# A change to a kernel

A Trainium2 kernel in raw Bass. Each change is traced through the code before it is run; then its result is given, and at the end why.

## The kernel

This version passes the check below.

~~~python
from contextlib import ExitStack
import concourse.bass as bass
import numpy as np
from concourse import mybir
F32 = mybir.dt.float32
F32R = mybir.dt.float32r
BF16 = mybir.dt.bfloat16
I32 = mybir.dt.int32
ALU = mybir.AluOpType
ACT = mybir.ActivationFunctionType
AX_X = mybir.AxisListType.X
P = 128
BATCH = 512
FIELDS = 39
D = 16
MAPS = 128
PARTS = 3
PF = PARTS * FIELDS
GROUPS = BATCH // P
CB = 32
CHUNKS = BATCH // CB
PER_GROUP = P // CB
N = CB * D
SHIFTS = (FIELDS + 1) // 2
PER_TILE = 3
T0 = -(-SHIFTS // PER_TILE)
FI, GJ = 10, 4
PAIR, LONE, WHOLE = (0, 1), 2, 3
CUTS = len(PAIR) + 1
FIRST_ORDER = (LONE, *PAIR, WHOLE)
AHEAD = 2
FQ, GQ = P // 32, P // GJ
SB = 8
SUBS = CB // SB
FG = FIELDS + 1
H1, H2 = 512, 256
HALF = BATCH // 2
FIRST_GATHERS = 12
ITEMS0 = T0 + 1 + AHEAD
ITEMS = T0 + 1 + FI
def tile_rows(t):
    return FIELDS * min(PER_TILE, SHIFTS - PER_TILE * t)
def build_program(nc, a):
    w1_rows = a["L0_rec_f1"].rearrange("(f q j) m -> f q (j m)", f=FIELDS, j=GJ)
    w2_rows = a["L0_rec_f2"].rearrange("(f g) m -> g f m", f=FIELDS)
    x1_dram = nc.dram_tensor("x1_dram", [CHUNKS, MAPS, N], F32, kind="Internal").ap()
    with ExitStack() as ctx:
        def sb(name, shape, dt=F32):
            return ctx.enter_context(nc.sbuf_tensor(name, shape, dt))
        def bank(name, shape, dt=F32):
            return ctx.enter_context(nc.psum_tensor(name, shape, dt))
        def sem(name):
            return ctx.enter_context(nc.semaphore(name))
        sel_field = sb("sel_field", [PF, FI, P], BF16)
        sel_shift = sb("sel_shift", [PF, T0 + 1, PER_TILE * FIELDS], BF16)
        sel_sum = sb("sel_sum", [PF, FIELDS], BF16)
        ident_b = sb("ident_b", [P, P], BF16)
        ident = sb("ident", [P, P])
        mask = sb("mask", [P, SB])
        w0 = sb("w0", [PER_TILE * FIELDS, T0, MAPS])
        w1_hi = sb("w1_hi", [P, FI, CUTS, MAPS], F32R)
        w1_lo = sb("w1_lo", [P, FI, CUTS, MAPS], F32R)
        w1_whole = sb("w1_whole", [P, FI, MAPS])
        w2 = sb("w2", [P, FIELDS, MAPS])
        ids = sb("ids_sb", [P, GROUPS, FIELDS], I32)
        ids_now = sb("ids_now", [P, FIELDS], I32)
        emb = sb("emb", [P, FIELDS, D])
        emb_parts = sb("emb_parts", [P, D, PF], BF16)
        x0_parts = sb("x0_parts", [PF, CHUNKS * SUBS, D, SB], BF16)
        x0_thrice = sb("x0_thrice", [PER_TILE * FIELDS, N])
        z0 = sb("z0", [PER_TILE * FIELDS, 2, N])
        x1 = sb("x1", [MAPS, N])
        x1_pat = sb("x1_pat", [P, 2, GJ, N])
        z1 = sb("z1", [P, 2, GJ - 1, N])
        z1_hi = sb("z1_hi", [P, 2, CUTS, N], F32R)
        z1_lo = sb("z1_lo", [P, 2, CUTS, N], F32R)
        x2 = sb("x2", [MAPS, SUBS, D * SB])
        x2_t = sb("x2_t", [P, SUBS, MAPS])
        x0_diag = sb("x0_diag", [P, SUBS, SB, FG])
        g_sum = sb("g_sum", [MAPS, FG, HALF + CB])
        out0 = sb("out0", [MAPS, BATCH])
        out1 = sb("out1", [MAPS, BATCH])
        out2 = sb("out2", [MAPS, BATCH])
        dense = sb("dense_sb", [P, GROUPS, D])
        bias1 = sb("bias1", [P, H1 // P])
        bias2 = sb("bias2", [P, H2 // P])
        wt3 = sb("wt3", [P, H2 // P])
        wt1 = x1_pat[:, 0, 0:3, :]
        wt1_dense = x1_pat[0:D, 0, 3, :]
        wt2 = x1_pat[:, 1, 0:2, :].rearrange("p a (k n) -> p (a k) n", k=2)
        z1_flat = z1[:, :, :, :].rearrange("p a j n -> p (a j) n")
        h1 = z1_flat[:, 0:H1 // P, :]
        h2 = z1_flat[:, H1 // P:H1 // P + H2 // P, :]
        dense_t = x1[0:D, :]
        y = x2[0:1, :, :].rearrange("o s n -> o (s n)")
        g_flat = g_sum[:, :, :].rearrange("g f b -> g (f b)")
        w1_raw = g_flat[:, 0:FI * GJ * MAPS].rearrange("p (f j m) -> p f j m", f=FI, j=GJ)
        w0_mirror = g_flat[0:PER_TILE * FIELDS, FI * GJ * MAPS:FI * GJ * MAPS + T0 * MAPS].rearrange(
            "p (t m) -> p t m", t=T0)
        x1_choice = x2[:, :, :].rearrange("p j (o q) -> p j o q", o=FQ)
        pat = bank("pat", [P, 2, N])
        acc1 = bank("acc1", [MAPS, N])
        acc0 = bank("acc0", [MAPS, N])
        z1_lone = bank("z1_lone", [P, 2, N])
        misc = bank("misc", [P, 2, N])
        turned = misc[:, 0, :]
        sums = misc[:, 1, 0:SB * FG]
        tail_sums = [sums, z1_lone[:, 1, 0:SB * FG]]
        x0_t = turned[:, 0:SUBS * FIELDS].rearrange("p (s f) -> p s f", s=SUBS)
        x2t_ps = turned.rearrange("p (s m) -> p s m", s=SUBS)
        parts_t = misc[:, :, :].bitcast(BF16).rearrange("p a (d b) -> p (a d) b", b=P)
        h1_bank = [pat[:, 0, :], pat[:, 1, :], acc0[:], z1_lone[:, 0, :]]
        h2_bank = [misc[:, 0, :], misc[:, 1, :]]
        x1_first_bank = [acc1[:], misc[:, 0, :], misc[:, 1, :], z1_lone[:, 1, :]]
        y_bank = z1_lone[0:1, 1, :]
        consts_in = sem("consts_in")
        w0_in = sem("w0_in")
        w1_in = sem("w1_in")
        w2_in = sem("w2_in")
        dense_in = sem("dense_in")
        wt1_in = sem("wt1_in")
        wt2_in = sem("wt2_in")
        small_in = sem("small_in")
        ids_in = sem("ids_in")
        ids_staged = sem("ids_staged")
        gathered = sem("gathered")
        split_step = sem("split_step")
        parts_turned = sem("parts_turned")
        parts_kept = sem("parts_kept")
        w0_ready = sem("w0_ready")
        w1_pad = sem("w1_pad")
        w1_hi_ready = sem("w1_hi_ready")
        w1_lo_ready = sem("w1_lo_ready")
        w1_whole_ready = sem("w1_whole_ready")
        mask_set = sem("mask_set")
        dense_turned = sem("dense_turned")
        dense_kept = sem("dense_kept")
        pat_ready = sem("pat_ready")
        thrice_ready = sem("thrice_ready")
        z0_ready = sem("z0_ready")
        l0_step = sem("l0_step")
        x1_ready = sem("x1_ready")
        choice_ready = sem("choice_ready")
        x1_first_made = sem("x1_first_made")
        x1_first_kept = sem("x1_first_kept")
        x1_stored = sem("x1_stored")
        x1_pat_in = sem("x1_pat_in")
        out0_ready = sem("out0_ready")
        z1_ready = sem("z1_ready")
        lone_ready = sem("lone_ready")
        pair_hi_ready = sem("pair_hi_ready")
        pair_lo_ready = sem("pair_lo_ready")
        lone_hi_ready = sem("lone_hi_ready")
        lone_lo_ready = sem("lone_lo_ready")
        whole_step = sem("whole_step")
        pair_high_step = sem("pair_high_step")
        pair_step = sem("pair_step")
        l1_step = sem("l1_step")
        x2_ready = sem("x2_ready")
        x2_turned = sem("x2_turned")
        x2t_ready = sem("x2t_ready")
        x0t_ready = sem("x0t_ready")
        diag_ready = sem("diag_ready")
        g_ready = sem("g_ready")
        g_kept = sem("g_kept")
        out2_done = sem("out2_done")
        out2_ready = sem("out2_ready")
        out1_ready = sem("out1_ready")
        h1_done = sem("h1_done")
        h1_ready = sem("h1_ready")
        h2_done = sem("h2_done")
        h2_ready = sem("h2_ready")
        y_done = sem("y_done")
        y_ready = sem("y_ready")
        y_out = sem("y_out")
        def at_least(eng, s, value):
            if not isinstance(value, int) or value > 0:
                eng.wait_ge(s, value)
        def is_first(c):
            return isinstance(c, int) and c == 0
        def over_chunks(eng, body, halfway):
            body(0, False, 1, 0, None)
            body(1, False, 1, 0, None)
            with eng.Fori(0, GROUPS - 2) as t:
                body(t * PER_GROUP + 2, False, t + 1, 0, t + 1)
                with eng.Fori(1, PER_GROUP) as q:
                    body(t * PER_GROUP + q + 2, False, t + 2, 0, None)
            halfway()
            body(CHUNKS - PER_GROUP - 2, False, GROUPS - 1, -HALF, GROUPS - 1)
            with eng.Fori(CHUNKS - PER_GROUP - 1, CHUNKS - 2) as c:
                body(c, False, GROUPS, -HALF, None)
            body(CHUNKS - 2, False, GROUPS, -HALF, None)
            body(CHUNKS - 1, True, GROUPS, -HALF, None)
        def shifts(i):
            return [0] if i == 0 else [t for t in (2 * i - 1, 2 * i) if t < T0]
        def order(last):
            fields = [("field", i + AHEAD) for i in range(FI - AHEAD if last else FI)]
            if last:
                return fields
            found = []
            for i, field in enumerate(fields):
                found.append(field)
                if i == 0:
                    found.append(("thrice", 0))
                found += [("shift", t) for t in shifts(i)]
            return found
        def pattern_ready(eng, c, last, what):
            n = order(last).index(what)
            at_least(eng, pat_ready, c * ITEMS + ITEMS0 + n + 1)
            return n % 2
        block = ctx.enter_context(nc.Block())
        @block.sync
        def _(sp):
            sp.dma_start(ids[:], a["ids"].rearrange("(t p) f -> p t f", p=P)).then_inc(ids_in, 16)
            for dst, name in ((ident_b, "ident_b"), (sel_shift, "sel_shift"), (sel_field, "sel_field"),
                              (sel_sum, "sel_sum"), (ident, "ident"), (mask, "mask")):
                sp.dma_start(dst[:], a[name]).then_inc(consts_in, 16)
            sp.dma_start(w0[:], a["w0_upper"]).then_inc(w0_in, 16)
            sp.dma_start(w0_mirror, a["w0_lower"]).then_inc(w0_in, 16)
            sp.dma_start(dense[:], a["dense_ctx"].rearrange("(t p) d -> p t d", p=P)).then_inc(dense_in, 16)
            for fq in range(FQ):
                fields = min(FI, FIELDS - FI * fq)
                sp.dma_start(w1_raw[32 * fq:32 * fq + 32, 0:fields, :, :].rearrange("p f j m -> p f (j m)"),
                             w1_rows[FI * fq:FI * fq + fields, :, :].rearrange("f q n -> q f n")).then_inc(w1_in, 16)
            sp.dma_start(w2[:], w2_rows).then_inc(w2_in, 16)
            with nc.allow_non_contiguous_dma(reason="a few hundred words"):
                sp.dma_start(bias1[:], a["b_top1"].rearrange("(k p) -> p k", p=P)).then_inc(small_in, 16)
                sp.dma_start(bias2[:], a["b_top2"].rearrange("(k p) -> p k", p=P)).then_inc(small_in, 16)
                sp.dma_start(wt3[:], a["W_top3"].rearrange("(k p) o -> p (k o)", p=P)).then_inc(small_in, 16)
            def spread(c):
                at_least(sp, x1_ready, c + 1)
                sp.dma_start(x1_dram[c], x1[:]).then_inc(x1_stored, 16)
                at_least(sp, x1_stored, 16 * c)
                if not (isinstance(c, int) and c == 1):
                    at_least(sp, z1_ready, FI * c - FI)
                for fq in range(FQ):
                    sp.dma_start(x1_pat[32 * fq:32 * fq + 32, c % 2, :, :].rearrange("q j n -> q (j n)"),
                                 x1_dram[c].rearrange("(q j) n -> q (j n)", j=GJ)).then_inc(x1_pat_in, 16)
            spread(1)
            with sp.Fori(2, CHUNKS) as c:
                spread(c)
            sp.wait_ge(z1_ready, FI * (CHUNKS - 1))
            sp.dma_start(wt1, a["W_top1"][0:3 * MAPS, :].rearrange("(k p) n -> p k n", p=P)).then_inc(wt1_in, 16)
            sp.dma_start(wt1_dense, a["W_top1"][3 * MAPS:3 * MAPS + D, :]).then_inc(wt1_in, 16)
            sp.wait_ge(z1_ready, FI * CHUNKS)
            sp.dma_start(wt2, a["W_top2"].rearrange("(k p) n -> p k n", p=P)).then_inc(wt2_in, 16)
            sp.wait_ge(y_ready, 1)
            sp.dma_start(a["out"].rearrange("b o -> o b"), y).then_inc(y_out, 16)
            sp.wait_ge(y_out, 16)
        @block.gpsimd
        def _(pool):
            def stage_ids(t):
                if not is_first(t):
                    pool.wait_ge(gathered, t * (16 * FIELDS))
                pool.tensor_copy(ids_now[:], ids[:, bass.ds(t, 1), :].rearrange("p o f -> p (o f)")).then_inc(ids_staged, 1)
                at_least(pool, ids_staged, t + 1)
                at_least(pool, split_step, t * 4)
            def gather(fields):
                for f in fields:
                    pool.indirect_dma_start(
                        out=emb[:, f, :], out_offset=None, in_=a[f"tbl_{f}"][:, :],
                        in_offset=bass.IndirectOffsetOnAxis(ap=ids_now[:, f:f + 1], axis=0),
                    ).then_inc(gathered, 16)
            def cut_pair(c, i):
                at_least(pool, pair_hi_ready, c * FI + i + 1)
                if not (is_first(c) and i < 2):
                    at_least(pool, pair_step, c * FI + (i - 1))
                pool.tensor_tensor(z1_lo[:, i % 2, 0:2, :], z1[:, i % 2, 0:2, :],
                                   z1_hi[:, i % 2, 0:2, :].bitcast(F32), ALU.subtract).then_inc(pair_lo_ready, 1)
            def body(c, last, fields):
                for i in range(FI):
                    if i + AHEAD < FI:
                        cut_pair(c, i + AHEAD)
                    elif not last:
                        cut_pair(c + 1, i + AHEAD - FI)
                    share = 3 if i < 4 else 1
                    gather(fields[:share])
                    fields = fields[share:]
            def part_of(fields, q, n):
                size = -(-len(fields) // n)
                return fields[size * q:size * q + size]
            pool.wait_ge(ids_in, 16)
            stage_ids(0)
            gather(range(FIELDS))
            pool.wait_ge(w1_hi_ready, 1)
            pool.tensor_tensor(w1_lo[:], w1_raw[:, :, 0:CUTS, :], w1_hi[:].bitcast(F32),
                               ALU.subtract).then_inc(w1_lo_ready, 1)
            stage_ids(1)
            gather(range(FIRST_GATHERS))
            for i in range(AHEAD):
                cut_pair(0, i)
            for c in range(2):
                body(c, False, part_of(range(FIRST_GATHERS, FIELDS), c, 2))
            with pool.Fori(0, GROUPS - 2) as t:
                body(t * PER_GROUP + 2, False, [])
                stage_ids(t + 2)
                for q in range(1, PER_GROUP):
                    body(t * PER_GROUP + q + 2, False, part_of(range(FIELDS), q - 1, PER_GROUP - 1))
            with pool.Fori(CHUNKS - PER_GROUP - 2, CHUNKS - 2) as c:
                body(c, False, [])
            body(CHUNKS - 2, False, [])
            body(CHUNKS - 1, True, [])
        @block.vector
        def _(dve):
            def cut_embeddings(t, k):
                value = emb[:, :, :].rearrange("p f d -> p d f")
                part = [emb_parts[:, :, FIELDS * j:FIELDS * j + FIELDS] for j in range(PARTS)]
                if k == 0:
                    at_least(dve, gathered, t * (16 * FIELDS) + 16 * FIELDS)
                    at_least(dve, parts_turned, t)
                    dve.tensor_copy(part[0], value).then_inc(split_step, 1)
                elif k == 1:
                    at_least(dve, split_step, t * 4 + 1)
                    dve.tensor_tensor(value, value, part[0], ALU.subtract).then_inc(split_step, 1)
                elif k == 2:
                    at_least(dve, split_step, t * 4 + 2)
                    dve.tensor_copy(part[1], value).then_inc(split_step, 1)
                else:
                    at_least(dve, split_step, t * 4 + 3)
                    dve.tensor_tensor(part[2], value, part[1], ALU.subtract).then_inc(split_step, 1)
            dve.memset(w1_raw[32 * (FQ - 1):P, FI - 1, :, :], 0.0).then_inc(w1_pad, 1)
            dve.wait_ge(consts_in, 96)
            dve.tensor_copy(x0_diag[:, :, :, FIELDS], mask[:].rearrange("p (o b) -> p o b", o=1)
                            .to_broadcast([P, SUBS, SB])).then_inc(mask_set, 1)
            for j in range(GJ):
                dve.tensor_copy(x1_choice[:, j, :, :], ident[:].rearrange("p (o q j) -> p j o q", o=1, j=GJ)[:, j, :, :]
                                .to_broadcast([P, FQ, GQ])).then_inc(choice_ready, 1)
            dve.wait_ge(w0_in, 32)
            dve.tensor_tensor(w0[:], w0[:], w0_mirror, ALU.add).then_inc(w0_ready, 1)
            for k in range(4):
                cut_embeddings(0, k)
            def products0(c, t, bank_of):
                rows = tile_rows(t)
                if t == 0:
                    at_least(dve, thrice_ready, c + 1)
                if not (isinstance(c, int) and c == 0 and t < 2):
                    at_least(dve, l0_step, c * T0 + max(t - 1, 0))
                dve.tensor_tensor(z0[0:rows, t % 2, :], pat[0:rows, bank_of, :], x0_thrice[0:rows, :],
                                  ALU.mult).then_inc(z0_ready, 1)
            def products1(c, i, bank_of):
                early = is_first(c) and i < 2
                first = i == 0 and is_first(c)
                if first:
                    dve.wait_ge(x1_first_kept, 1)
                elif i == 0:
                    at_least(dve, x1_pat_in, c * (16 * FQ))
                if not early:
                    at_least(dve, lone_lo_ready, c * FI + (i - 1))
                dve.tensor_tensor(z1_lone[:, i % 2, :], pat[:, bank_of, :], x1_pat[:, c % 2, LONE, :],
                                  ALU.mult).then_inc(lone_ready, 1)
                if not early:
                    at_least(dve, pair_lo_ready, c * FI + (i - 1))
                    at_least(dve, whole_step, c * FI + (i - 1))
                if first:
                    dve.wait_ge(x1_first_kept, 1 + len(PAIR))
                dve.tensor_tensor(z1[:, i % 2, 0:2, :], pat[:, bank_of:bank_of + 1, :].to_broadcast([P, 2, N]),
                                  x1_pat[:, c % 2, 0:2, :], ALU.mult)
                if first:
                    dve.wait_ge(x1_first_kept, GJ)
                dve.tensor_tensor(z1[:, i % 2, 2, :], pat[:, bank_of, :], x1_pat[:, c % 2, WHOLE, :],
                                  ALU.mult).then_inc(z1_ready, 1)
            def cut_lone(c, i):
                at_least(dve, lone_hi_ready, c * FI + i + 1)
                if not (is_first(c) and i < 2):
                    at_least(dve, l1_step, c * FI + (i - 1))
                dve.tensor_tensor(z1_lo[:, i % 2, LONE, :], z1_lone[:, i % 2, :],
                                  z1_hi[:, i % 2, LONE, :].bitcast(F32), ALU.subtract).then_inc(lone_lo_ready, 1)
            def sum_x1(c):
                at_least(dve, x1_ready, c + 1)
                dve.tensor_reduce(out0[:, bass.ds(c * CB, CB)].rearrange("m (s b) -> m s b", s=SUBS),
                                  x1[:].rearrange("m (s d b) -> m s b d", s=SUBS, d=D),
                                  AX_X, ALU.add).then_inc(out0_ready, 1)
            def diagonal(c, s):
                if s == 0:
                    at_least(dve, x0t_ready, c + 1)
                    at_least(dve, g_ready, c * SUBS)
                dve.tensor_tensor(
                    x0_diag[:, s, :, 0:FIELDS], x0_t[:, s:s + 1, :].to_broadcast([P, SB, FIELDS]),
                    mask[:].rearrange("p (b o) -> p b o", o=1).to_broadcast([P, SB, FIELDS]),
                    ALU.mult).then_inc(diag_ready, 1)
            for t in range(T0):
                dve.wait_ge(pat_ready, t + 2)
                products0(0, t, (t + 1) % 2)
            for i in range(AHEAD):
                dve.wait_ge(pat_ready, T0 + 2 + i)
                products1(0, i, (T0 + 1 + i) % 2)
            sum_x1(0)
            cut_lone(0, 0)
            def body(c, last, groups, place, group):
                for i in range(FI):
                    if not is_first(c):
                        for s in range(SUBS) if i == 4 else []:
                            diagonal(c - 1, s)
                    if i + AHEAD < FI:
                        products1(c, i + AHEAD, pattern_ready(dve, c, last, ("field", i + AHEAD)))
                    elif not last:
                        products1(c + 1, i + AHEAD - FI, pattern_ready(dve, c, last, ("field", i + AHEAD)))
                    if i + 1 < FI:
                        cut_lone(c, i + 1)
                    elif not last:
                        cut_lone(c + 1, 0)
                    if not last:
                        for t in shifts(i):
                            products0(c + 1, t, pattern_ready(dve, c, last, ("shift", t)))
                    if group is not None and 1 <= i < 5:
                        cut_embeddings(group, i - 1)
                    if i == 6 and not last:
                        sum_x1(c + 1)
            over_chunks(dve, body, lambda: None)
            for s in range(SUBS):
                diagonal(CHUNKS - 1, s)
            dve.wait_ge(dense_turned, 1)
            dve.wait_ge(x1_stored, 16 * (CHUNKS - 1))
            dve.wait_ge(out0_ready, CHUNKS)
            dve.tensor_copy(dense_t, pat[0:D, 0, :]).then_inc(dense_kept, 1)
        @block.scalar
        def _(act):
            def keep_parts(t):
                at_least(act, parts_turned, t + 1)
                act.copy(x0_parts[:, bass.ds(t * (PER_GROUP * SUBS), PER_GROUP * SUBS), :, :],
                         parts_t[0:PF, :, :].rearrange("r d (s b) -> r s d b", b=SB)).then_inc(parts_kept, 1)
            def keep_thrice(c, bank_of):
                at_least(act, z0_ready, c * T0)
                act.copy(x0_thrice[:], pat[0:PER_TILE * FIELDS, bank_of, :]).then_inc(thrice_ready, 1)
            def keep_x1(c):
                at_least(act, l0_step, c * T0 + T0)
                at_least(act, x1_stored, c * 16 - 16)
                at_least(act, out0_ready, c)
                act.copy(x1[:], acc0[:]).then_inc(x1_ready, 1)
            def keep_x2(c):
                at_least(act, l1_step, c * FI + FI)
                at_least(act, x2_turned, c)
                act.copy(x2[:], acc1[:].rearrange("m (s n) -> m s n", s=SUBS)).then_inc(x2_ready, 1)
            def keep_x2_t(c):
                at_least(act, x2_turned, c + 1)
                at_least(act, g_ready, c * SUBS)
                act.copy(x2_t[:], x2t_ps).then_inc(x2t_ready, 1)
            def keep_g(c, s, place, bank_of=sums):
                at_least(act, g_ready, c * SUBS + s + 1)
                act.copy(g_sum[:, :, bass.ds(c * CB + (s * SB + place), SB)],
                         bank_of.rearrange("g (b f) -> g f b", b=SB)).then_inc(g_kept, 1)
            def high_pair(c, i):
                at_least(act, z1_ready, c * FI + i + 1)
                if not (is_first(c) and i < 2):
                    at_least(act, pair_high_step, c * FI + (i - 1))
                    at_least(act, pair_lo_ready, c * FI + (i - 1))
                act.copy(z1_hi[:, i % 2, 0:2, :], z1[:, i % 2, 0:2, :]).then_inc(pair_hi_ready, 1)
            def high_lone(c, i):
                at_least(act, lone_ready, c * FI + i + 1)
                if not (is_first(c) and i < 2):
                    at_least(act, l1_step, c * FI + (i - 1))
                act.copy(z1_hi[:, i % 2, LONE, :], z1_lone[:, i % 2, :]).then_inc(lone_hi_ready, 1)
            act.wait_ge(w1_in, 16 * FQ)
            act.wait_ge(w1_pad, 1)
            act.copy(w1_hi[:], w1_raw[:, :, 0:CUTS, :]).then_inc(w1_hi_ready, 1)
            act.copy(w1_whole[:], w1_raw[:, :, WHOLE, :]).then_inc(w1_whole_ready, 1)
            keep_parts(0)
            act.wait_ge(pat_ready, 1)
            keep_thrice(0, 0)
            keep_x1(0)
            for n, j in enumerate(FIRST_ORDER):
                act.wait_ge(x1_first_made, n + 1)
                act.copy(x1_pat[:, 0, j, :], x1_first_bank[n]).then_inc(x1_first_kept, 1)
            high_lone(0, 0)
            for i in range(AHEAD):
                high_pair(0, i)
            def body(c, last, groups, place, group):
                for i in range(FI):
                    if i == 0 and not last:
                        keep_thrice(c + 1, pattern_ready(act, c, last, ("thrice", 0)))
                    if i + 1 < FI:
                        high_lone(c, i + 1)
                    elif not last:
                        high_lone(c + 1, 0)
                    if i == FI - 1:
                        keep_x2(c)
                    if i + AHEAD < FI:
                        high_pair(c, i + AHEAD)
                    elif not last:
                        high_pair(c + 1, i + AHEAD - FI)
                    if i == 4 and not is_first(c):
                        keep_x2_t(c - 1)
                    if i == 4 and not last:
                        keep_x1(c + 1)
                    if i == 5 and group is not None:
                        keep_parts(group)
                    if i - 6 in range(SUBS) and not is_first(c):
                        keep_g(c - 1, i - 6, place)
            def halfway():
                act.copy(out1[:, 0:HALF], g_sum[:, FIELDS, 0:HALF]).then_inc(out1_ready, 1)
                act.wait_ge(out1_ready, 1)
                act.wait_ge(out2_done, 1)
                act.copy(out2[:, 0:HALF], acc0[:, 0:HALF]).then_inc(out2_ready, 1)
            over_chunks(act, body, halfway)
            keep_x2_t(CHUNKS - 1)
            for s in range(SUBS):
                keep_g(CHUNKS - 1, s, -HALF, tail_sums[s % 2])
            act.wait_ge(g_kept, CHUNKS * SUBS)
            act.copy(out1[:, HALF + CB:BATCH], g_sum[:, FIELDS, CB:HALF]).then_inc(out1_ready, 1)
            act.copy(out1[:, HALF:HALF + CB], g_sum[:, FIELDS, HALF:HALF + CB]).then_inc(out1_ready, 1)
            act.wait_ge(out2_done, 2)
            act.copy(out2[:, HALF + CB:BATCH], acc1[:, 0:HALF - CB]).then_inc(out2_ready, 1)
            act.copy(out2[:, HALF:HALF + CB], acc1[:, HALF - CB:HALF]).then_inc(out2_ready, 1)
            act.wait_ge(small_in, 48)
            for m in range(H1 // P):
                act.wait_ge(h1_done, m + 1)
                act.activation(h1[:, m, :], h1_bank[m], ACT.Relu, bias=bias1[:, m:m + 1]).then_inc(h1_ready, 1)
            for m in range(H2 // P):
                act.wait_ge(h2_done, m + 1)
                act.activation(h2[:, m, :], h2_bank[m], ACT.Relu, bias=bias2[:, m:m + 1]).then_inc(h2_ready, 1)
            act.wait_ge(y_done, 1)
            act.copy(y, y_bank).then_inc(y_ready, 1)
        @block.tensor
        def _(pe):
            def turn_parts(t):
                at_least(pe, split_step, t * 4 + 4)
                if not is_first(t):
                    at_least(pe, g_kept, t * (PER_GROUP * SUBS) - (PER_GROUP - 1) * SUBS)
                    at_least(pe, x2t_ready, t * PER_GROUP - (PER_GROUP - 2))
                for d in range(D):
                    last = pe.transpose(parts_t[0:PF, d, :], emb_parts[:, d, :], ident_b[:])
                last.then_inc(parts_turned, 1)
            def parts(c):
                return x0_parts[:, bass.ds(c * SUBS, SUBS), :, :].rearrange("r s d b -> r (s d b)")
            def pattern(sel, c, bank_of):
                pe.matmul(pat[0:sel.shape[1], bank_of, :], sel, parts(c), start=True, stop=True).then_inc(pat_ready, 1)
            def body_pattern(c, last, what):
                n = order(last).index(what)
                if n >= 2:
                    before, k = order(last)[n - 2]
                    if before == "field":
                        at_least(pe, z1_ready, c * FI + k + 1)
                    elif before == "thrice":
                        at_least(pe, thrice_ready, c + 2)
                    else:
                        at_least(pe, z0_ready, c * T0 + (T0 + k + 1))
                else:
                    at_least(pe, z1_ready, c * FI + n + 1)
                kind, k = what
                if kind == "field":
                    pattern(sel_field[:, k % FI, :], c + k // FI, n % 2)
                elif kind == "thrice":
                    pattern(sel_shift[:, T0, :], c + 1, n % 2)
                else:
                    pattern(sel_shift[:, k, 0:tile_rows(k)], c + 1, n % 2)
            def layer0(c, t, halves=0):
                at_least(pe, z0_ready, c * T0 + t + 1)
                if t == 0:
                    at_least(pe, x1_ready, c)
                    if halves:
                        at_least(pe, out2_ready, halves)
                rows = tile_rows(t)
                pe.matmul(acc0[:], w0[0:rows, t, :], z0[0:rows, t % 2, :],
                          start=(t == 0), stop=(t == T0 - 1)).then_inc(l0_step, 1)
            def layer1_whole(c, i):
                at_least(pe, z1_ready, c * FI + i + 1)
                if i == 0:
                    at_least(pe, x2_ready, c)
                pe.matmul(acc1[:], w1_whole[:, i, :], z1[:, i % 2, 2, :],
                          start=(i == 0), stop=False).then_inc(whole_step, 1)
            def layer1_high(i, j):
                pe.matmul(acc1[:], w1_hi[:, i, j, :], z1_hi[:, i % 2, j, :], start=False, stop=False)
                return pe.matmul(acc1[:], w1_lo[:, i, j, :], z1_hi[:, i % 2, j, :], start=False, stop=False)
            def layer1_low(i, j, stop=False):
                return pe.matmul(acc1[:], w1_hi[:, i, j, :], z1_lo[:, i % 2, j, :], start=False, stop=stop)
            def layer1_pair_high(c, i, j):
                if j == PAIR[0]:
                    at_least(pe, pair_hi_ready, c * FI + i + 1)
                last = layer1_high(i, j)
                if j == PAIR[-1]:
                    last.then_inc(pair_high_step, 1)
            def layer1_pair_low(c, i):
                at_least(pe, pair_lo_ready, c * FI + i + 1)
                for j in PAIR:
                    last = layer1_low(i, j)
                last.then_inc(pair_step, 1)
            def layer1_lone(c, i):
                at_least(pe, lone_hi_ready, c * FI + i + 1)
                layer1_high(i, LONE)
                at_least(pe, lone_lo_ready, c * FI + i + 1)
                layer1_low(i, LONE, stop=(i == FI - 1)).then_inc(l1_step, 1)
            def turn_x0(c):
                at_least(pe, x2t_ready, c)
                for s in range(SUBS):
                    last = pe.matmul(x0_t[:, s, :],
                                     x0_parts[:, bass.ds(c * SUBS + s, 1), :, :].rearrange("r o d b -> r (o d b)"),
                                     sel_sum[:], start=True, stop=True)
                last.then_inc(x0t_ready, 1)
            def turn_x2(c):
                at_least(pe, x2_ready, c + 1)
                at_least(pe, diag_ready, c * SUBS + SUBS)
                for s in range(SUBS):
                    last = pe.transpose(x2t_ps[:, s, :], x2[:, s, :], ident[:])
                last.then_inc(x2_turned, 1)
            def sum_products(c, s, kept, into):
                if s == 0:
                    at_least(pe, x2t_ready, c + 1)
                at_least(pe, g_kept, kept)
                pe.matmul(into, x2_t[:, s, :],
                          x0_diag[:, s, :, :].rearrange("p b f -> p (b f)"), start=True, stop=True).then_inc(g_ready, 1)
            def layer2(acc, first):
                for f in range(FIELDS):
                    last = pe.matmul(acc[:, 0:HALF], w2[:, f, :], g_sum[:, f, first:first + HALF],
                                     start=(f == 0), stop=(f == FIELDS - 1))
                last.then_inc(out2_done, 1)
            pe.wait_ge(consts_in, 96)
            pe.wait_ge(mask_set, 1)
            turn_parts(0)
            pe.wait_ge(parts_kept, 1)
            pattern(sel_shift[:, T0, :], 0, 0)
            pe.wait_ge(w0_ready, 1)
            for t in range(T0):
                if t == 1:
                    pe.wait_ge(thrice_ready, 1)
                elif t >= 2:
                    pe.wait_ge(z0_ready, t - 1)
                pattern(sel_shift[:, t, 0:tile_rows(t)], 0, (t + 1) % 2)
                if t >= 1:
                    layer0(0, t - 1)
            for i in range(AHEAD):
                pe.wait_ge(z0_ready, T0 - 1 + i)
                if i == 0:
                    pattern(sel_field[:, i, :], 0, (T0 + 1 + i) % 2)
                    layer0(0, T0 - 1)
                else:
                    pattern(sel_field[:, i, :], 0, (T0 + 1 + i) % 2)
            pe.wait_ge(choice_ready, GJ)
            pe.wait_ge(x1_ready, 1)
            for n, j in enumerate(FIRST_ORDER):
                pe.matmul(x1_first_bank[n], x1_choice[:, j, :, :].rearrange("p o q -> p (o q)"), x1[:], start=True, stop=True).then_inc(x1_first_made, 1)
            pe.wait_ge(w1_whole_ready, 1)
            pe.wait_ge(w1_hi_ready, 1)
            pe.wait_ge(w1_lo_ready, 1)
            def body(c, last, groups, place, group):
                for i in range(FI):
                    if i + AHEAD < FI or not last:
                        body_pattern(c, last, ("field", i + AHEAD))
                    if i == 0:
                        at_least(pe, parts_kept, groups)
                        if not last:
                            body_pattern(c, last, ("thrice", 0))
                        if not is_first(c):
                            turn_x0(c - 1)
                    layer1_whole(c, i)
                    now = [] if last else shifts(i)
                    before = [] if last or i == 0 else shifts(i - 1)
                    for t in before:
                        layer0(c + 1, t, halves=1 if place else 0)
                    layer1_pair_high(c, i, PAIR[0])
                    if len(now) == 2:
                        body_pattern(c, last, ("shift", now[0]))
                    layer1_pair_high(c, i, PAIR[1])
                    layer1_pair_low(c, i)
                    if i == 5 and group is not None:
                        turn_parts(group)
                    if len(now) == 2:
                        body_pattern(c, last, ("shift", now[1]))
                    layer1_lone(c, i)
                    if len(now) == 1:
                        body_pattern(c, last, ("shift", now[0]))
                    if i == 4 and not is_first(c):
                        turn_x2(c - 1)
                    if i - 6 in range(SUBS) and not is_first(c):
                        if i == 6 and group is not None:
                            at_least(pe, parts_kept, group + 1)
                        sum_products(c - 1, i - 6, (c - 1) * SUBS + (i - 6), sums)
            def halfway():
                pe.wait_ge(w2_in, 16)
                pe.wait_ge(g_kept, CHUNKS // 2 * SUBS)
                layer2(acc0, 0)
            over_chunks(pe, body, halfway)
            turn_x0(CHUNKS - 1)
            pe.wait_ge(dense_in, 16)
            for t in range(GROUPS):
                last = pe.transpose(pat[0:D, 0, P * t:P * t + P], dense[:, t, :], ident[:])
            last.then_inc(dense_turned, 1)
            pe.wait_ge(wt1_in, 32)
            pe.wait_ge(out0_ready, CHUNKS)
            def top1_out0(m):
                pe.matmul(h1_bank[m], wt1[:, 0, P * m:P * m + P], out0[:], start=True, stop=False)
            def top1_dense(m):
                pe.matmul(h1_bank[m], wt1_dense[:, P * m:P * m + P], dense_t, start=False, stop=False)
            for m in range(1, H1 // P):
                top1_out0(m)
            turn_x2(CHUNKS - 1)
            pe.wait_ge(dense_kept, 1)
            top1_dense(1)
            top1_dense(2)
            before = (CHUNKS - 1) * SUBS
            sum_products(CHUNKS - 1, 0, before, tail_sums[0])
            sum_products(CHUNKS - 1, 1, before, tail_sums[1])
            top1_out0(0)
            sum_products(CHUNKS - 1, 2, before + 1, tail_sums[0])
            top1_dense(0)
            sum_products(CHUNKS - 1, 3, before + 2, tail_sums[1])
            top1_dense(3)
            pe.wait_ge(g_kept, CHUNKS * SUBS)
            layer2(acc1, CB)
            pe.wait_ge(out1_ready, 3)
            for m in range(H1 // P):
                pe.matmul(h1_bank[m], wt1[:, 1, P * m:P * m + P], out1[:], start=False, stop=False)
            pe.wait_ge(out2_ready, 3)
            for m in range(H1 // P):
                pe.matmul(h1_bank[m], wt1[:, 2, P * m:P * m + P], out2[:], start=False, stop=True).then_inc(h1_done, 1)
            pe.wait_ge(wt2_in, 16)
            for k in range(H1 // P):
                pe.wait_ge(h1_ready, k + 1)
                for m in range(H2 // P):
                    mm = pe.matmul(h2_bank[m], wt2[:, k, P * m:P * m + P], h1[:, k, :],
                                   start=(k == 0), stop=(k == H1 // P - 1))
                    if k == H1 // P - 1:
                        mm.then_inc(h2_done, 1)
            pe.wait_ge(small_in, 48)
            for k in range(H2 // P):
                pe.wait_ge(h2_ready, k + 1)
                last = pe.matmul(y_bank, wt3[:, k:k + 1], h2[:, k, :], start=(k == 0), stop=(k == H2 // P - 1))
            last.then_inc(y_done, 1)
def selectors():
    field = np.zeros((PARTS, FIELDS, FI, P), np.float32)
    for i in range(FI):
        for row in range(P):
            f = FI * (row // GQ) + i
            if f < FIELDS:
                field[:, f, i, row] = 1
    shift = np.zeros((PARTS, FIELDS, T0 + 1, PER_TILE, FIELDS), np.float32)
    for g in range(FIELDS):
        for u in range(PER_TILE):
            shift[:, g, T0, u, g] = 1
            for t in range(T0):
                shift[:, (g + PER_TILE * t + u) % FIELDS, t, u, g] = 1
    total = np.zeros((PARTS, FIELDS, FIELDS), np.float32)
    total[:, np.arange(FIELDS), np.arange(FIELDS)] = 1
    return (field.reshape(PF, FI, P), shift.reshape(PF, T0 + 1, PER_TILE * FIELDS), total.reshape(PF, FIELDS))
def shift_rows():
    upper = np.full((PER_TILE * FIELDS, T0), -1)
    lower = np.full((PER_TILE * FIELDS, T0), -1)
    for s in range(SHIFTS):
        for g in range(FIELDS):
            row, t, h = FIELDS * (s % PER_TILE) + g, s // PER_TILE, (g + s) % FIELDS
            upper[row, t] = g * FIELDS + h
            if s:
                lower[row, t] = h * FIELDS + g
    return upper, lower
def kernel(**inputs):
    import concourse.bacc as bacc
    import ml_dtypes
    from concourse.bass_utils import run_bass_kernel_spmd
    arrays = {name: np.ascontiguousarray(value) for name, value in inputs.items()}
    bf16 = np.dtype(ml_dtypes.bfloat16)
    field, shift, total = selectors()
    arrays["sel_field"], arrays["sel_shift"], arrays["sel_sum"] = field.astype(bf16), shift.astype(bf16), total.astype(bf16)
    arrays["ident"] = np.eye(P, dtype=np.float32)
    arrays["ident_b"] = np.eye(P, dtype=np.float32).astype(bf16)
    arrays["mask"] = np.tile(np.eye(SB, dtype=np.float32), (P // SB, 1))
    w0_rows = arrays.pop("L0_rec_f0")
    for name, rows in zip(("w0_upper", "w0_lower"), shift_rows()):
        laid = np.zeros((*rows.shape, MAPS), w0_rows.dtype)
        laid[rows >= 0] = w0_rows[rows[rows >= 0]]
        arrays[name] = laid
    nc = bacc.Bacc("TRN2", target_bir_lowering=False, num_devices=1)
    a = {name: nc.dram_tensor(f"in_{name}", value.shape, mybir.dt.from_np(value.dtype), kind="ExternalInput").ap()
         for name, value in arrays.items()}
    a["out"] = nc.dram_tensor("out_y", (BATCH, 1), F32, kind="ExternalOutput").ap()
    build_program(nc, a)
    result = run_bass_kernel_spmd(nc, [{f"in_{name}": value for name, value in arrays.items()}], core_ids=[0])
    return result.results[0]["out_y"]
~~~

## The check

Each version is built for the chip and then run in the instruction-level simulator with its race detector on. The run must end, and the outputs must be finite and agree with the reference within bounds. A version can fail by a data race, a semaphore race, a deadlock, NaN or inf, wrong values, a read of memory that it has not written, or a refusal by the build. The simulator fills memory that was never written with NaN and refuses most reads of bytes that still belong to an earlier tile.

## Change 1, to the kernel above

~~~diff
--- before.py
+++ after.py
@@ -38,11 +38,27 @@
 FIRST_GATHERS = 12
 ITEMS0 = T0 + 1 + AHEAD
 ITEMS = T0 + 1 + FI
+SMALL_ROWS = 10 * P
+def fold(rows):
+    parts = max(n for n in range(1, P + 1) if rows % n == 0)
+    return parts, rows // parts
+def runs(fields):
+    found = []
+    for n, f in enumerate(fields):
+        if found and found[-1][1] + found[-1][2] == f:
+            found[-1] = (*found[-1][:2], found[-1][2] + 1)
+        else:
+            found.append((n, f, 1))
+    return found
 def tile_rows(t):
     return FIELDS * min(PER_TILE, SHIFTS - PER_TILE * t)
 def build_program(nc, a):
     w1_rows = a["L0_rec_f1"].rearrange("(f q j) m -> f q (j m)", f=FIELDS, j=GJ)
     w2_rows = a["L0_rec_f2"].rearrange("(f g) m -> g f m", f=FIELDS)
+    small = [f for f in range(FIELDS) if fold(a[f"tbl_{f}"].shape[0])[1] <= SMALL_ROWS // P]
+    large = [f for f in range(FIELDS) if f not in small]
+    folds = [fold(a[f"tbl_{f}"].shape[0]) for f in small]
+    place_of = [D * sum(k for _, k in folds[:n]) for n in range(len(small))]
     x1_dram = nc.dram_tensor("x1_dram", [CHUNKS, MAPS, N], F32, kind="Internal").ap()
     with ExitStack() as ctx:
         def sb(name, shape, dt=F32):
@@ -57,6 +73,7 @@
         ident_b = sb("ident_b", [P, P], BF16)
         ident = sb("ident", [P, P])
         mask = sb("mask", [P, SB])
+        row_numbers = {k: sb(f"row_numbers_{k}_sb", [P, k]) for k in sorted({k for _, k in folds})}
         w0 = sb("w0", [PER_TILE * FIELDS, T0, MAPS])
         w1_hi = sb("w1_hi", [P, FI, CUTS, MAPS], F32R)
         w1_lo = sb("w1_lo", [P, FI, CUTS, MAPS], F32R)
@@ -98,6 +115,10 @@
         w0_mirror = g_flat[0:PER_TILE * FIELDS, FI * GJ * MAPS:FI * GJ * MAPS + T0 * MAPS].rearrange(
             "p (t m) -> p t m", t=T0)
         x1_choice = x2[:, :, :].rearrange("p j (o q) -> p j o q", o=FQ)
+        tables = z1[:, :, :, :].rearrange("p a j n -> p (a j n)")
+        one_hot = x1_pat[:, :, :, :].rearrange("p a j n -> p (a j n)")[:, 0:3 * SMALL_ROWS].rearrange(
+            "p (n k s) -> p n k s", n=3, s=P)
+        small_ids = x1[:, 0:FIELDS]
         pat = bank("pat", [P, 2, N])
         acc1 = bank("acc1", [MAPS, N])
         acc0 = bank("acc0", [MAPS, N])
@@ -111,6 +132,15 @@
         parts_t = misc[:, :, :].bitcast(BF16).rearrange("p a (d b) -> p (a d) b", b=P)
         h1_bank = [pat[:, 0, :], pat[:, 1, :], acc0[:], z1_lone[:, 0, :]]
         h2_bank = [misc[:, 0, :], misc[:, 1, :]]
+        ids_bank = [pat[:, n // 4, P * (n % 4):P * (n % 4) + P] for n in range(8)] + \
+                   [z1_lone[:, n // 4, P * (n % 4):P * (n % 4) + P] for n in range(8)] + \
+                   [acc1[:, P * n:P * n + P] for n in range(4)]
+        small_halves = [small[:len(small) // 2], small[len(small) // 2:]]
+        chosen_half = [acc0, misc[:, 1, :]]
+        def chosen(n, count=1):
+            h = int(n >= len(small_halves[0]))
+            n -= h * len(small_halves[0])
+            return chosen_half[h][:, D * n:D * (n + count)]
         x1_first_bank = [acc1[:], misc[:, 0, :], misc[:, 1, :], z1_lone[:, 1, :]]
         y_bank = z1_lone[0:1, 1, :]
         consts_in = sem("consts_in")
@@ -122,7 +152,16 @@
         wt2_in = sem("wt2_in")
         small_in = sem("small_in")
         ids_in = sem("ids_in")
+        ident_in = sem("ident_in")
         ids_staged = sem("ids_staged")
+        rows_in = sem("rows_in")
+        tables_in = sem("tables_in")
+        small_ids_ready = sem("small_ids_ready")
+        ids_spread = sem("ids_spread")
+        one_hot_ready = sem("one_hot_ready")
+        chosen_ready = sem("chosen_ready")
+        chosen_kept = sem("chosen_kept")
+        first_parts_kept = sem("first_parts_kept")
         gathered = sem("gathered")
         split_step = sem("split_step")
         parts_turned = sem("parts_turned")
@@ -212,8 +251,11 @@
         @block.sync
         def _(sp):
             sp.dma_start(ids[:], a["ids"].rearrange("(t p) f -> p t f", p=P)).then_inc(ids_in, 16)
+            sp.dma_start(ident[:], a["ident"]).then_inc(ident_in, 16)
+            for k, numbers in row_numbers.items():
+                sp.dma_start(numbers[:], a[f"row_numbers_{k}"]).then_inc(rows_in, 16)
             for dst, name in ((ident_b, "ident_b"), (sel_shift, "sel_shift"), (sel_field, "sel_field"),
-                              (sel_sum, "sel_sum"), (ident, "ident"), (mask, "mask")):
+                              (sel_sum, "sel_sum"), (mask, "mask")):
                 sp.dma_start(dst[:], a[name]).then_inc(consts_in, 16)
             sp.dma_start(w0[:], a["w0_upper"]).then_inc(w0_in, 16)
             sp.dma_start(w0_mirror, a["w0_lower"]).then_inc(w0_in, 16)
@@ -251,7 +293,7 @@
         def _(pool):
             def stage_ids(t):
                 if not is_first(t):
-                    pool.wait_ge(gathered, t * (16 * FIELDS))
+                    pool.wait_ge(gathered, t * (16 * FIELDS) - 16 * len(small))
                 pool.tensor_copy(ids_now[:], ids[:, bass.ds(t, 1), :].rearrange("p o f -> p (o f)")).then_inc(ids_staged, 1)
                 at_least(pool, ids_staged, t + 1)
                 at_least(pool, split_step, t * 4)
@@ -281,7 +323,7 @@
                 return fields[size * q:size * q + size]
             pool.wait_ge(ids_in, 16)
             stage_ids(0)
-            gather(range(FIELDS))
+            gather(large)
             pool.wait_ge(w1_hi_ready, 1)
             pool.tensor_tensor(w1_lo[:], w1_raw[:, :, 0:CUTS, :], w1_hi[:].bitcast(F32),
                                ALU.subtract).then_inc(w1_lo_ready, 1)
@@ -306,7 +348,7 @@
                 value = emb[:, :, :].rearrange("p f d -> p d f")
                 part = [emb_parts[:, :, FIELDS * j:FIELDS * j + FIELDS] for j in range(PARTS)]
                 if k == 0:
-                    at_least(dve, gathered, t * (16 * FIELDS) + 16 * FIELDS)
+                    at_least(dve, gathered, t * (16 * FIELDS) + 16 * len(large))
                     at_least(dve, parts_turned, t)
                     dve.tensor_copy(part[0], value).then_inc(split_step, 1)
                 elif k == 1:
@@ -319,7 +361,19 @@
                     at_least(dve, split_step, t * 4 + 3)
                     dve.tensor_tensor(part[2], value, part[1], ALU.subtract).then_inc(split_step, 1)
             dve.memset(w1_raw[32 * (FQ - 1):P, FI - 1, :, :], 0.0).then_inc(w1_pad, 1)
-            dve.wait_ge(consts_in, 96)
+            dve.wait_ge(ids_in, 16)
+            dve.tensor_copy(small_ids, ids[:, 0, :]).then_inc(small_ids_ready, 1)
+            dve.wait_ge(rows_in, 16 * len(row_numbers))
+            for n, (used, k) in enumerate(folds):
+                dve.wait_ge(ids_spread, min(4 * (n // 4) + 4, len(small)))
+                if n >= 3:
+                    dve.wait_ge(chosen_ready, n - 2)
+                dve.tensor_tensor(
+                    one_hot[0:used, n % 3, 0:k, :],
+                    ids_bank[n][0:used, :].rearrange("p (o s) -> p o s", o=1).to_broadcast([used, k, P]),
+                    row_numbers[k][0:used, :].rearrange("p (k o) -> p k o", o=1).to_broadcast([used, k, P]),
+                    ALU.is_equal).then_inc(one_hot_ready, 1)
+            dve.wait_ge(consts_in, 80)
             dve.tensor_copy(x0_diag[:, :, :, FIELDS], mask[:].rearrange("p (o b) -> p o b", o=1)
                             .to_broadcast([P, SUBS, SB])).then_inc(mask_set, 1)
             for j in range(GJ):
@@ -327,6 +381,7 @@
                                 .to_broadcast([P, FQ, GQ])).then_inc(choice_ready, 1)
             dve.wait_ge(w0_in, 32)
             dve.tensor_tensor(w0[:], w0[:], w0_mirror, ALU.add).then_inc(w0_ready, 1)
+            dve.wait_ge(chosen_kept, sum(len(runs(fields)) for fields in small_halves))
             for k in range(4):
                 cut_embeddings(0, k)
             def products0(c, t, bank_of):
@@ -450,13 +505,27 @@
                 if not (is_first(c) and i < 2):
                     at_least(act, l1_step, c * FI + (i - 1))
                 act.copy(z1_hi[:, i % 2, LONE, :], z1_lone[:, i % 2, :]).then_inc(lone_hi_ready, 1)
+            for f, (used, k), place in zip(small, folds, place_of):
+                act.dma_start(tables[0:used, place:place + k * D],
+                              a[f"tbl_{f}"].rearrange("(p k) d -> p (k d)", p=used)).then_inc(tables_in, 16)
             act.wait_ge(w1_in, 16 * FQ)
             act.wait_ge(w1_pad, 1)
             act.copy(w1_hi[:], w1_raw[:, :, 0:CUTS, :]).then_inc(w1_hi_ready, 1)
             act.copy(w1_whole[:], w1_raw[:, :, WHOLE, :]).then_inc(w1_whole_ready, 1)
-            keep_parts(0)
+            done = 0
+            for fields in small_halves:
+                act.wait_ge(chosen_ready, done + len(fields))
+                for n, f, count in runs(fields):
+                    act.copy(emb[:, f:f + count, :].rearrange("p f d -> p (f d)"),
+                             chosen(done + n, count)).then_inc(chosen_kept, 1)
+                done += len(fields)
+            act.wait_ge(parts_turned, 1)
+            act.copy(x0_parts[:, 0:SUBS, :, :],
+                     parts_t[0:PF, :, 0:CB].rearrange("r d (s b) -> r s d b", b=SB)).then_inc(first_parts_kept, 1)
             act.wait_ge(pat_ready, 1)
             keep_thrice(0, 0)
+            act.copy(x0_parts[:, SUBS:PER_GROUP * SUBS, :, :],
+                     parts_t[0:PF, :, CB:P].rearrange("r d (s b) -> r s d b", b=SB)).then_inc(parts_kept, 1)
             keep_x1(0)
             for n, j in enumerate(FIRST_ORDER):
                 act.wait_ge(x1_first_made, n + 1)
@@ -603,10 +672,22 @@
                     last = pe.matmul(acc[:, 0:HALF], w2[:, f, :], g_sum[:, f, first:first + HALF],
                                      start=(f == 0), stop=(f == FIELDS - 1))
                 last.then_inc(out2_done, 1)
-            pe.wait_ge(consts_in, 96)
-            pe.wait_ge(mask_set, 1)
+            pe.wait_ge(ident_in, 16)
+            pe.wait_ge(small_ids_ready, 1)
+            for n, f in enumerate(small):
+                pe.matmul(ids_bank[n], small_ids[:, f:f + 1].to_broadcast([P, P]), ident[:],
+                          start=True, stop=True).then_inc(ids_spread, 1)
+            pe.wait_ge(tables_in, 16 * len(small))
+            for n, (used, k) in enumerate(folds):
+                pe.wait_ge(one_hot_ready, n + 1)
+                for j in range(k):
+                    place = place_of[n] + D * j
+                    last = pe.matmul(chosen(n), one_hot[0:used, n % 3, j, :],
+                                     tables[0:used, place:place + D], start=(j == 0), stop=(j == k - 1))
+                last.then_inc(chosen_ready, 1)
+            pe.wait_ge(consts_in, 80)
             turn_parts(0)
-            pe.wait_ge(parts_kept, 1)
+            pe.wait_ge(first_parts_kept, 1)
             pattern(sel_shift[:, T0, :], 0, 0)
             pe.wait_ge(w0_ready, 1)
             for t in range(T0):
@@ -625,6 +706,7 @@
                 else:
                     pattern(sel_field[:, i, :], 0, (T0 + 1 + i) % 2)
             pe.wait_ge(choice_ready, GJ)
+            pe.wait_ge(parts_kept, 1)
             pe.wait_ge(x1_ready, 1)
             for n, j in enumerate(FIRST_ORDER):
                 pe.matmul(x1_first_bank[n], x1_choice[:, j, :, :].rearrange("p o q -> p (o q)"), x1[:], start=True, stop=True).then_inc(x1_first_made, 1)
@@ -752,6 +834,9 @@
     arrays["ident"] = np.eye(P, dtype=np.float32)
     arrays["ident_b"] = np.eye(P, dtype=np.float32).astype(bf16)
     arrays["mask"] = np.tile(np.eye(SB, dtype=np.float32), (P // SB, 1))
+    for k in {fold(len(arrays[f"tbl_{f}"]))[1] for f in range(FIELDS)}:
+        if k <= SMALL_ROWS // P:
+            arrays[f"row_numbers_{k}"] = np.arange(P * k, dtype=np.float32).reshape(P, k)
     w0_rows = arrays.pop("L0_rec_f0")
     for name, rows in zip(("w0_upper", "w0_lower"), shift_rows()):
         laid = np.zeros((*rows.shape, MAPS), w0_rows.dtype)
~~~

### Trace

1. Hunks in order.
- Helpers `fold`, `runs`; lists `small`, `large`, `folds`, `place_of`.
- New SBUF `row_numbers_k`; views `tables` (over `z1`), `one_hot` (over `x1_pat`), `small_ids` (over `x1`).
- PSUM views `ids_bank` (over `pat`, `z1_lone`, `acc1`) and `chosen_half` (over `acc0`, `misc[:, 1]`); new semaphores.
- SP: `ident` moves to `ident_in`, row numbers are loaded, `consts_in` totals 80.
- Pool: group 0 gathers only `large`; the `gathered` thresholds shrink.
- DVE: id cast, one-hots, a wait on `chosen_kept`.
- ACT: table DMAs, copies into `emb`, the first parts copy split in two.
- PE: id spreading, selection matmuls, loss of the `mask_set` wait, moved `parts_kept` wait.
- Host: `row_numbers_k` arrays.

2. Counts of constants. Five DMAs remain in the loop (`ident_b`, three selectors, `mask`), so 5 x 16 = 80 matches both waits. DVE still reads `ident` for `x1_choice` but never waits on `ident_in`. Is that ordered? DVE earlier passes `dve.wait_ge(ids_spread, ...)`, which PE increments only after `pe.wait_ge(ident_in, 16)`. The order is transitive as long as `small` is not empty.

3. Removed `pe.wait_ge(mask_set, 1)`. The column `x0_diag[..., FIELDS]` is read by `sum_products`. PE waits `choice_ready` at 4 and later `diag_ready`, both incremented by DVE instructions after the mask copy. The Trainium skill calls VectorE's queue strict FIFO, and these later instructions write the same tensor's other columns. The ordering that the mask copy had is still covered.

4. Spreading ids. DVE writes `x1[:, 0:39]` as fp32 after `ids_in`, then `small_ids_ready`. PE's stationary is column f broadcast to 128 columns and its moving operand is `ident`: out[m, s] = sum over p of id[p] * I[p, s] = id[s] on each m. All terms are finite because only the 39 written columns are read. Both operands are fp32, in SBUF, output in PSUM. `x1` is next written by `keep_x1`, after `l0_step` reaches 7, behind these matmuls on PE.

5. `ids_bank` collisions. Entries 0-3 are `pat` bank 0, 4-7 `pat` bank 1, 8-11 and 12-15 the `z1_lone` banks, 16-19 `acc1`. DVE for n = 0 waits `ids_spread` 4, for n = 5 waits 8, for n = 17 waits 20 or the total. So each four-entry bank is filled before DVE reads it, and PE works on another bank or on `acc0`/`misc`. Each start flag clears bits, not data, so the neighbours in a bank keep their values. There are 20 entries; the table sizes are not printed, so whether `small` has more than 20 members is not shown, nor whether the sum of k is at most 192 for `tables` (3072 words, 16 per k).

6. One-hots. `one_hot` takes 3 x 1280 = 3840 of 4096 words of `x1_pat`; k = 1280/128 = 10 matches the limit. Input 0 is PSUM and input 1 SBUF, so only one tensor comes from PSUM. For n = 3, slot 0 is reused after `chosen_ready` 1, meaning table 0 is done; n = 4 waits 2; last n waits n - 2. PE waits `one_hot_ready` n + 1. No cycle: PE's table n - 3 needs only one-hot n - 3.

7. Selection value. For a table of rows = used * k, `tables[p, j*16:]` holds row p*k + j, and `row_numbers[p, j]` is p*k + j. The one-hot is [used, 128 samples]; the product is [128, 16] with start at j = 0 and stop at j = k - 1. Unused partitions are outside `0:used` in every operand. `row_numbers_k` is made on the host by the same `fold` and the same bound of 10, so each key used in the build exists.

8. `chosen` banks. Half 0 goes to `acc0`, half 1 to `misc[:, 1]`; up to 32 columns blocks of 16 fit. Groups run one after another in a bank, so a start clears no open group. ACT reads half 0 only after `chosen_ready` equals its length, when PE has moved to the other bank; half 1 likewise after its last. `turn_parts(0)` rewrites `misc` only after `split_step` 4, and DVE's cuts wait for all `chosen_kept`. `acc0` is rewritten by `layer0` later still. `runs` is called per half, so `count` never crosses a half, and `done + n` gives the right column. Number of increments equals the sum of runs DVE waits for.

9. `emb` completeness and `gathered`. Group 0 has 16*len(large). `stage_ids(1)` waits 624 - 16*len(small), the same number, and then `split_step` 4 before overwriting `emb`. For t = 2 the wait is 1248 - 16*len(small), exactly group 0 plus 39 gathers; `cut_embeddings(1, 0)` waits 624 + 16*len(large), the same. t = 3 follows the same formula. No gathers of a later stage can be in flight before those waits, since the stage follows `split_step`.

10. Aliased buffers. `tables` in `z1`: DMA then PE reads, then DVE's `products1` after `x1_first_kept`, which follows PE's `x1_first_made`. `x1_pat` is overwritten by ACT after `x1_first_made`; the slot 1 DMA waits `x1_ready` 2, later. Are pads read before a write? None; only written ranges are read.

11. Split parts copy. ACT writes chunk 0 (`0:SUBS`) then increments `first_parts_kept`; PE then runs only chunk 0 patterns. The second copy covers rows 4 to 15 from `parts_t` columns 32 to 127. PE next writes `misc` through `x1_first_bank`; does that collide with ACT's read? `pe.wait_ge(parts_kept, 1)` comes before that loop, which closes it. Chunk 1's patterns come in `body(0)`, after the same wait. `parts_kept` is still 1 for group 0.

12. Deadlock order. ACT issues its DMAs, waits `w1_in` and `w1_pad` (DVE's first instruction), then `chosen_ready`. DVE runs one-hots with PE, then waits ACT. PE waits `ident_in`, `small_ids_ready`, `tables_in`, then one-hots. Afterwards ACT waits `pat_ready` 1, given after `first_parts_kept`. PE's `thrice_ready` 1 comes before the second ACT copy. No cycle.

13. Space. The old tensors come to about 211274 bytes against about 212,800 (about 208 KiB), about 1,500 spare. New tensors are at most 4*(1+...+10) = 220 bytes, or a few hundred with padding. They fit; PSUM is unchanged.

14. Weighing. No ordered pair was left open and the new operands are legal. The riskiest new access is ACT's late read of `parts_t` in `misc`, closed by `pe.wait_ge(parts_kept, 1)` before `x1_first_bank`. The residual doubt is the unprinted table sizes against 20 id slots and 192 k units. The forecast is a pass.

Verdict before the run: it passes the check (chance of passing: 83 in 100).

### Result

The version passed the check.

## Why change 1 passed

A near version failed with a data race:

~~~text
PsumBankConflict: PSUM bank conflict (core 0): DVE READ(pat) and the earlier PE WRITE(pat) both use PSUM bank 0, partitions 0-31, and nothing orders them: the earlier instruction is PE instruction #4 and engine DVE is only synchronized with PE instructions through #1.
Prior Instruction I-3520 :  PE Matmult out=[dt.float32@pat_set+384:[[1024, 128], [1, 128]]] in=[dt.float32@ident_set:[[128, 128], [1, 128]], dt.float32@x1_set+3:[[512, 128], [0, 128]]] start_tensor_calc=True stop_tensor_calc=True tile_size=(128, 128) tile_position=(0, 0)  update:S[ids_spread]++1
[cut]
~~~

From that version to this one (the hunks that bear on the fault; 6 others are left out):

~~~diff
--- before.py
+++ after.py
@@ -360,5 +364,15 @@
             dve.wait_ge(ids_in, 16)
             dve.tensor_copy(small_ids, ids[:, 0, :]).then_inc(small_ids_ready, 1)
-            dve.wait_ge(consts_in, 96)
+            dve.wait_ge(rows_in, 16 * len(row_numbers))
+            for n, (used, k) in enumerate(folds):
+                dve.wait_ge(ids_spread, min(4 * (n // 4) + 4, len(small)))
+                if n >= 3:
+                    dve.wait_ge(chosen_ready, n - 2)
+                dve.tensor_tensor(
+                    one_hot[0:used, n % 3, 0:k, :],
+                    ids_bank[n][0:used, :].rearrange("p (o s) -> p o s", o=1).to_broadcast([used, k, P]),
+                    row_numbers[k][0:used, :].rearrange("p (k o) -> p k o", o=1).to_broadcast([used, k, P]),
+                    ALU.is_equal).then_inc(one_hot_ready, 1)
+            dve.wait_ge(consts_in, 80)
             dve.tensor_copy(x0_diag[:, :, :, FIELDS], mask[:].rearrange("p (o b) -> p o b", o=1)
                             .to_broadcast([P, SUBS, SB])).then_inc(mask_set, 1)
@@ -368,15 +382,5 @@
             dve.wait_ge(w0_in, 32)
             dve.tensor_tensor(w0[:], w0[:], w0_mirror, ALU.add).then_inc(w0_ready, 1)
-            dve.wait_ge(rows_in, 16 * len(row_numbers))
-            for n, (used, k) in enumerate(folds):
-                dve.wait_ge(ids_spread, n + 1)
-                if n >= 3:
-                    dve.wait_ge(chosen_ready, n - 2)
-                dve.tensor_tensor(
-                    one_hot[0:used, n % 3, 0:k, :],
-                    ids_bank[n][0:used, :].rearrange("p (o s) -> p o s", o=1).to_broadcast([used, k, P]),
-                    row_numbers[k][0:used, :].rearrange("p (k o) -> p k o", o=1).to_broadcast([used, k, P]),
-                    ALU.is_equal).then_inc(one_hot_ready, 1)
-            dve.wait_ge(chosen_kept, len(runs(small)))
+            dve.wait_ge(chosen_kept, sum(len(runs(fields)) for fields in small_halves))
             for k in range(4):
                 cut_embeddings(0, k)
~~~

The place most easily broken is DVE's read of `ids_bank[n]`. Four spread id columns share one PSUM bank: entries 0 to 3 all lie in `pat[:, 0, :]`. DVE must therefore wait until PE has written the last of the four, not only its own. The line that does this is `dve.wait_ge(ids_spread, min(4 * (n // 4) + 4, len(small)))`: 4 for n = 0 to 3, 8 for n = 4 to 7, cut to the list's length at the end. PE's later matmuls then write other banks.

The near version had `dve.wait_ge(ids_spread, n + 1)`. Its message fits n = 0. DVE is synchronized with PE only "through #1", while "PE instruction #4" writes `pat_set+384` from `x1_set+3`, which is entry 3 of the same bank. The words differ but the bank is the same. The diff deletes that loop further down in DVE's stream and places it earlier with the new wait.

The deciding rule is in the message and in the Trainium skill's PSUM page: two engines on one bank and 32-partition quadrant need an order between them, whatever the addresses.

On a chip. No chip run of this version is shown, and a pass in the simulator leaves that open.

The trace in hindsight. The forecast was right. Step 5 decided it: it computed the waits 4, 8 and 20-or-total and saw that each bank is filled before DVE reads it. That is the very conflict the near version met, although step 14 ranked the late `parts_t` read as riskier.

Step 3 is false in "these later instructions write the same tensor's other columns": the four `choice_ready` copies write `x1_choice`, which lies in `x2`; only the `diag_ready` instructions write `x0_diag`.

Step 13's bytes recount to 211274. Steps 5 and 14 left open the unprinted table sizes; the pass indicates that `small` fits the 20 entries and `tables` its 192 units of k.

To carry over. When an engine reads one slice of a PSUM bank that PE fills by several matmuls, check that its wait counts the last matmul into that bank and quadrant, not only the one for the slice read, or that PE waits for the read before its later matmuls there.
